# Scheduling and buffering of the inverse-transform row loads: earlier prefetch for every task, and the last task's extra sets placed in the idle forward buffers

A Trainium2 kernel in raw Bass, reviewed for correctness before it was run.

## The reference

~~~python
import numpy as np
import jax
import jax.numpy as jnp
def _softmax(x, axis=-1):
    return jax.nn.softmax(x, axis=axis)
def _gelu(x):
    return jax.nn.gelu(x, approximate=True)
def _silu(x):
    return jax.nn.silu(x)
def _sigmoid(x):
    return jax.nn.sigmoid(x)
def _layernorm(x, axis=-1, eps=1e-05):
    m = jnp.mean(x, axis=axis, keepdims=True)
    v = jnp.var(x, axis=axis, keepdims=True)
    return (x - m) / jnp.sqrt(v + eps)
def _scatter_add(tgt, idx, src, axis=0):
    return tgt.at[idx].add(src)
def _segment_sum(src, seg, n):
    return jax.ops.segment_sum(src, seg, n)
kernel_name = 'mk_conv_seq_d2_conv_nhwc768_r2_0c302d'
def setup_inputs(seed: int=0):
    np.random.seed(seed)
    _w = jnp.asarray
    def _rec_inputs():
        import jax
        import jax.numpy as jnp
        _gk = jax.random.key(seed)
        x = -2.692e-05 + 0.9999 * jax.random.normal(jax.random.fold_in(_gk, 1), (4, 45, 90, 384), jnp.float32)
        return x
    x = _rec_inputs()
    def _L0_conv_setup():
        import jax, jax.numpy as jnp
        import numpy as np
        NUM_BLOCKS = 8
        BLOCK = 48
        FACTOR = 1
        LAM = 0.01
        FRAC = 1.0
        SCALE = 0.02
        def _softshrink(v, lam):
            return jnp.where(v > lam, v - lam, jnp.where(v < -lam, v + lam, 0.0))
        key = jax.random.key(seed)
        k1, k2, k3, k4, k5 = jax.random.split(key, 5)
        B, H, W, C = (4, 45, 90, 384)
        x = jax.random.normal(k1, (B, H, W, C), jnp.float32)
        w1 = SCALE * jax.random.normal(k2, (2, NUM_BLOCKS, BLOCK, BLOCK * FACTOR), jnp.float32)
        b1 = SCALE * jax.random.normal(k3, (2, NUM_BLOCKS, BLOCK * FACTOR), jnp.float32)
        w2 = SCALE * jax.random.normal(k4, (2, NUM_BLOCKS, BLOCK * FACTOR, BLOCK), jnp.float32)
        b2 = SCALE * jax.random.normal(k5, (2, NUM_BLOCKS, BLOCK), jnp.float32)
        return {'x': x, 'w1': w1, 'b1': b1, 'w2': w2, 'b2': b2}
    _L0_conv_all = _L0_conv_setup()
    _L0_conv_in = {k: v for k, v in _L0_conv_all.items() if k in ('w1', 'b1', 'w2', 'b2')}
    del _L0_conv_all
    def _L1_conv_setup():
        import jax, jax.numpy as jnp
        import numpy as np
        NUM_BLOCKS = 8
        SPARSITY = 0.01
        HARD_FRAC = 1.0
        HSF = 1
        SCALE = 0.02
        def _softshrink(v, lam):
            return jnp.sign(v) * jnp.maximum(jnp.abs(v) - lam, 0.0)
        key = jax.random.key(seed)
        ks = jax.random.split(key, 5)
        B, H, W, C = (4, 45, 90, 384)
        nb, bs = (NUM_BLOCKS, C // NUM_BLOCKS)
        x = jax.random.normal(ks[0], (B, H, W, C), jnp.float32)
        w1 = SCALE * jax.random.normal(ks[1], (2, nb, bs, bs * HSF), jnp.float32)
        b1 = SCALE * jax.random.normal(ks[2], (2, nb, bs * HSF), jnp.float32)
        w2 = SCALE * jax.random.normal(ks[3], (2, nb, bs * HSF, bs), jnp.float32)
        b2 = SCALE * jax.random.normal(ks[4], (2, nb, bs), jnp.float32)
        return {'x': x, 'w1': w1, 'b1': b1, 'w2': w2, 'b2': b2}
    _L1_conv_all = _L1_conv_setup()
    _L1_conv_in = {k: v for k, v in _L1_conv_all.items() if k in ('w1', 'b1', 'w2', 'b2')}
    del _L1_conv_all
    return {'x': x, 'L0_conv_w1': _L0_conv_in['w1'], 'L0_conv_b1': _L0_conv_in['b1'], 'L0_conv_w2': _L0_conv_in['w2'], 'L0_conv_b2': _L0_conv_in['b2'], 'L1_conv_w1': _L1_conv_in['w1'], 'L1_conv_b1': _L1_conv_in['b1'], 'L1_conv_w2': _L1_conv_in['w2'], 'L1_conv_b2': _L1_conv_in['b2']}
def reference(x, L0_conv_w1, L0_conv_b1, L0_conv_w2, L0_conv_b2, L1_conv_w1, L1_conv_b1, L1_conv_w2, L1_conv_b2):
    import jax
    import jax.numpy as jnp
    def _L0_conv_ref(x, w1, b1, w2, b2):
        import jax, jax.numpy as jnp
        import numpy as np
        NUM_BLOCKS = 8
        BLOCK = 48
        FACTOR = 1
        LAM = 0.01
        FRAC = 1.0
        SCALE = 0.02
        def _softshrink(v, lam):
            return jnp.where(v > lam, v - lam, jnp.where(v < -lam, v + lam, 0.0))
        B, H, W, C = x.shape
        xf = x.astype(jnp.float32)
        f = jnp.fft.fft2(xf, axes=(1, 2), norm='ortho')
        Xh = f.real - f.imag
        Wf = W // 2 + 1
        Xh = Xh[:, :, :Wf, :].reshape(B, H, Wf, NUM_BLOCKS, BLOCK)
        total = H // 2 + 1
        kept = int(total * FRAC)
        lo, hi = (total - kept, min(total + kept, H))
        Xk = Xh[:, lo:hi, :kept]
        o1 = jax.nn.relu(jnp.einsum('bhwni,nio->bhwno', Xk, w1[0]) + b1[0])
        o2 = jnp.einsum('bhwni,nio->bhwno', o1, w2[0]) + b2[0]
        spec = jnp.zeros((B, H, Wf, NUM_BLOCKS, BLOCK), jnp.float32)
        spec = spec.at[:, lo:hi, :kept].set(_softshrink(o2, LAM))
        spec = spec.reshape(B, H, Wf, C).astype(jnp.complex64)
        y = jnp.fft.ifft2(spec, s=(H, W), axes=(1, 2), norm='ortho').real
        return y.astype(x.dtype) + x
    def _L1_conv_ref(x, w1, b1, w2, b2):
        import jax, jax.numpy as jnp
        import numpy as np
        NUM_BLOCKS = 8
        SPARSITY = 0.01
        HARD_FRAC = 1.0
        HSF = 1
        SCALE = 0.02
        def _softshrink(v, lam):
            return jnp.sign(v) * jnp.maximum(jnp.abs(v) - lam, 0.0)
        bias = x
        B, H, W, C = x.shape
        nb, bs = (NUM_BLOCKS, C // NUM_BLOCKS)
        Wh = W // 2 + 1
        xf = jnp.fft.rfft2(x.astype(jnp.float32), axes=(1, 2), norm='ortho')
        xf = xf.reshape(B, H, Wh, nb, bs)
        total_modes = H // 2 + 1
        kept_modes = int(total_modes * HARD_FRAC)
        r0 = total_modes - kept_modes
        r1 = min(total_modes + kept_modes, H)
        c1 = min(kept_modes, Wh)
        xs = xf[:, r0:r1, :c1]
        xr, xi = (jnp.real(xs), jnp.imag(xs))
        mm = lambda a, w: jnp.einsum('bhwni,nio->bhwno', a, w)
        o1r = jax.nn.relu(mm(xr, w1[0]) - mm(xi, w1[1]) + b1[0])
        o1i = jax.nn.relu(mm(xi, w1[0]) + mm(xr, w1[1]) + b1[1])
        o2r = _softshrink(mm(o1r, w2[0]) - mm(o1i, w2[1]) + b2[0], SPARSITY)
        o2i = _softshrink(mm(o1i, w2[0]) + mm(o1r, w2[1]) + b2[1], SPARSITY)
        z = jnp.zeros((B, H, Wh, nb, bs), jnp.complex64)
        z = z.at[:, r0:r1, :c1].set((o2r + 1j * o2i).astype(jnp.complex64))
        y = jnp.fft.irfft2(z.reshape(B, H, Wh, C), s=(H, W), axes=(1, 2), norm='ortho')
        return y.astype(x.dtype) + bias
    def _gn(v, G=32, eps=1e-05):
        B_, H_, W_, C_ = v.shape
        g = v.reshape(B_, H_, W_, G, C_ // G)
        m = jnp.mean(g, axis=(1, 2, 4), keepdims=True)
        s = jnp.var(g, axis=(1, 2, 4), keepdims=True)
        return ((g - m) / jnp.sqrt(s + eps)).reshape(v.shape)
    def _ln_c(v, eps=1e-06):
        m = jnp.mean(v, axis=-1, keepdims=True)
        s = jnp.var(v, axis=-1, keepdims=True)
        return (v - m) / jnp.sqrt(s + eps)
    def _ln_t(v, eps=1e-05):
        m = jnp.mean(v, axis=-1, keepdims=True)
        s = jnp.var(v, axis=-1, keepdims=True)
        return (v - m) / jnp.sqrt(s + eps)
    def _to_tokens(v):
        B_, H_, W_, C_ = v.shape
        return v.reshape(B_, H_ * W_, C_)
    def _from_tokens(t, like):
        return t.reshape(like.shape)
    x = _L0_conv_ref(x, L0_conv_w1, L0_conv_b1, L0_conv_w2, L0_conv_b2)
    x = _L1_conv_ref(x, L1_conv_w1, L1_conv_b1, L1_conv_w2, L1_conv_b2)
    return x
_drawn_inputs = setup_inputs
def setup_inputs(seed=0):
    import zlib
    import numpy as np
    out = dict(_drawn_inputs(seed))
    spreads = {}
    factors = {'L0_conv_w1': 8.0,
     'L0_conv_b1': 8.0,
     'L0_conv_w2': 8.0,
     'L0_conv_b2': 8.0,
     'L1_conv_w1': 4.64,
     'L1_conv_b1': 8.0,
     'L1_conv_w2': 3.845,
     'L1_conv_b2': 3.753}
    for name, (base, spread) in spreads.items():
        noise = np.random.default_rng([zlib.crc32(name.encode()), seed]).standard_normal(out[name].shape)
        drawn = base * np.exp(spread * noise) if base else spread * noise
        out[name] = jnp.asarray(drawn.astype(out[name].dtype))
    for name, factor in factors.items():
        out[name] = (out[name] * factor).astype(out[name].dtype)
    return out
~~~

## The kernel before

This version passed the check below.

~~~python
from contextlib import ExitStack
import numpy as np
import concourse.bass as bass
from concourse import mybir
F32 = mybir.dt.float32
ALU = mybir.AluOpType
ACT = mybir.ActivationFunctionType
B, H, W, C = 4, 45, 90, 384
KW, KWP = 23, 24
BS, NBLK = 48, 8
LAM = 0.01
HALVES = 2
HC = C // HALVES
TASKS = B * HALVES
STEP = 4
STEPS = -(-KW // STEP)
NSTEPS = TASKS * STEPS
GROUPS = -(-H // 4)
XCH = 8
NXC = -(-H // XCH)
IMGS, FS, BT, JR = 3, 4, 3, 3
LAST_POOL = (1, 4, 7, 10)
JSETS = [(0, 3), (3, 6), (6, 9), (9, 11), (11, 12)]
KH = [0] + [k for j in range(1, H // 2 + 1) for k in (j, H - j)]
def constants():
    norm = 1 / np.sqrt(H * W)
    w, kw, h, kh = np.arange(W), np.arange(KWP), np.arange(H), np.array(KH)
    parts = {}
    def put(name, rows, *at):
        full = np.zeros((128, rows.shape[1]))
        for a in at or (0,):
            full[a:a + rows.shape[0]] = rows
        parts[name] = full
    aw = 2 * np.pi * (np.outer(w, kw) % W) / W
    live = kw < KW
    put("w_fwd", np.concatenate([np.cos(aw) * live, -np.sin(aw) * live, np.zeros((W, 64 - 2 * KWP))], 1))
    ah = 2 * np.pi * (np.outer(h, kh) % H) / H
    co, si = np.cos(ah) * norm, np.sin(ah) * norm
    put("h_fwd", np.stack([np.concatenate([co, -si], 1), np.concatenate([si, co], 1)], 1).reshape(2 * H, 2 * H))
    put("h_inv_re", -np.concatenate([co.T, si.T], 1), 0, 64)
    put("h_inv_im", -np.concatenate([-si.T, co.T], 1), 0, 64)
    weight = np.where(kw == 0, 1.0, 2.0)[:KW, None]
    ai = aw.T[:KW]
    rows = np.stack([np.cos(ai) * weight, -np.sin(ai) * weight], 1).reshape(2 * KW, W)
    put("w_inv", np.concatenate([rows, np.zeros((2 * KW, 128 - W))], 1), 0, 64)
    put("ident", np.eye(128))
    sign = np.ones((128, 1))
    sign[BS:2 * BS] = -1
    put("sign", sign)
    lam = np.zeros((128, 1))
    lam[[BS, 64 + BS]] = LAM
    put("lam", lam)
    at, where = 0, {}
    for name, a in parts.items():
        where[name] = (at, a.shape[1])
        at += a.shape[1]
    return np.concatenate(list(parts.values()), 1).astype(np.float32), where
WCOLS = {"w10": HALVES * 2 * 64, "w20": HALVES * 2 * 64, "w1": 2 * HALVES * 2 * (2 * BS + 1), "w21": NBLK * 2 * BS,
         "bias0": HALVES * 2, "bias1": NBLK}
def weights(l0_w1, l0_b1, l0_w2, l0_b2, l1_w1, l1_b1, l1_w2, l1_b2):
    w = {n: np.zeros((128, m), np.float32) for n, m in WCOLS.items()}
    w10, w20 = w["w10"].reshape(128, HALVES, 2, 64), w["w20"].reshape(128, HALVES, 2, 64)
    w1, w21 = w["w1"].reshape(128, 2, HALVES * 2, 2 * BS + 1), w["w21"].reshape(128, NBLK, 2 * BS)
    bias0 = w["bias0"].reshape(128, HALVES, 2)
    bias0[:], w["bias1"][:] = 1.0, 1.0
    for n in range(NBLK):
        f, q, ab = n // 4, n // 2 % 2, n % 2
        w10[64 * ab:64 * ab + BS, f, q, 0:BS] = l0_w1[0, n]
        w20[64 * q:64 * q + BS, f, ab, 0:BS] = l0_w2[0, n]
        w20[64 * q + BS, f, ab, 0:BS] = l0_b2[0, n]
        bias0[64 * q:64 * q + BS, f, ab] = l0_b1[0, n]
        for i in range(2):
            w21[2 * BS, n, i * BS:(i + 1) * BS] = l1_b2[i, n]
            w["bias1"][i * BS:(i + 1) * BS, n] = l1_b1[i, n]
            for o in range(2):
                w1[64 * ab:64 * ab + BS, i, n // 2, o * BS:(o + 1) * BS] = l1_w1[i ^ o, n]
                w21[i * BS:(i + 1) * BS, n, o * BS:(o + 1) * BS] = l1_w2[i ^ o, n]
    return np.concatenate(list(w.values()), 1)
def kws(g):
    return min(STEP, KW - STEP * (g % STEPS))
def schedule():
    order = [("fwd", 0, g) for g in range(GROUPS)]
    order += [("load", 0), ("load", 1), ("a", 0), ("x", 0)]
    fwd, inv = [[] for _ in range(NSTEPS + 2)], [[] for _ in range(NSTEPS + 2)]
    for s in range(NSTEPS):
        t, i = divmod(s, STEPS)
        if 1 <= i < 4 and t + 1 < TASKS:
            fwd[s] = [("fwd", t + 1, 4 * (i - 1) + k) for k in range(4)]
        if i >= 3 and 0 < t < TASKS - 1:
            inv[s] = [("inv", t - 1, 3 * (i - 3) + k) for k in range(3)]
        if i == 0 and t > 1:
            inv[s] = [("inv", t - 2, 9 + k) for k in range(3)]
    held = [("inv", TASKS - 2, g) for g in range(GROUPS)]
    for s, n in ((NSTEPS - 2, 2), (NSTEPS - 1, 2), (NSTEPS, 3)):
        inv[s], held = held[:n], held[n:]
    for s in range(NSTEPS + 2):
        t, i = divmod(s, STEPS)
        if s + 2 < NSTEPS:
            order.append(("load", s + 2))
        if 0 < s <= NSTEPS:
            order.append(("c1", s - 1))
        order += inv[s][0:1]
        if s > 1:
            order.append(("e", s - 2))
        order += inv[s][1:2]
        if s < NSTEPS:
            order.append(("c0", s))
        if 0 < s <= NSTEPS:
            order.append(("d1", s - 1))
        if s < NSTEPS:
            order.append(("d0", s))
        if s < 3:
            order.append(("x", 2 * s + 1))
        order += fwd[s][0:2]
        if s + 1 < NSTEPS:
            order.append(("a", s + 1))
        if i == 2 and 0 < t < TASKS:
            order += [("rows", t - 1, j) for j in range(JR)]
        order += fwd[s][2:4]
        if s < 2:
            order.append(("x", 2 * s + 2))
        if 0 < s <= NSTEPS:
            order.append(("t", s - 1))
        order += inv[s][2:3]
    order += held
    order += [("rows", TASKS - 1, j) for j in range(JR)]
    order += [("inv", TASKS - 1, g) for g in range(GROUPS)]
    return order
def spectral_layers(nc, x, wts, const, out, where):
    ctx = ExitStack()
    with ctx:
        sb = lambda name, shape: ctx.enter_context(nc.sbuf_tensor(name, shape, F32))
        sem = lambda name: ctx.enter_context(nc.semaphore(name))
        scr_f = [nc.dram_tensor(f"scr_f{t}", (H, 2, KWP, HC), F32, kind="Internal").ap() for t in range(TASKS)]
        scr_i = [nc.dram_tensor(f"scr_i{t}", (KWP, 2, H, HC), F32, kind="Internal").ap() for t in range(TASKS)]
        img = [sb(f"img{k}", [128, H, HC]) for k in range(IMGS)]
        cst = sb("cst", [128, const.shape[1]])
        K = {n: cst[:, a:a + m] for n, (a, m) in where.items()}
        wt = sb("wt", [128, sum(WCOLS.values())])
        at, V = 0, {}
        for n, m in WCOLS.items():
            V[n] = wt[:, at:at + m]
            at += m
        w10 = [V["w10"].rearrange("p (f q o) -> p f q o", f=HALVES, q=2), sb("w10_neg", [128, HALVES, 2, 64])]
        w20 = V["w20"].rearrange("p (f q o) -> p f q o", f=HALVES, q=2)
        w1 = V["w1"].rearrange("p (r n o) -> p r n o", r=2, n=HALVES * 2)
        w21 = V["w21"].rearrange("p (n o) -> p n o", n=NBLK)
        bias0, bias1 = V["bias0"].rearrange("p (f q) -> p f q", f=HALVES), V["bias1"]
        fs = [sb(f"fs{k}", [128, 2 * HC]) for k in range(FS)]
        bt = [sb(f"bt{k}", [128, STEP * HC + 16]) for k in range(BT)]
        xs = [sb(f"xs{k}", [128, 2, STEP, 2 * H]) for k in range(2)]
        o10 = sb("o10", [128, 2, STEP * H])
        p0 = sb("p0", [128, 2, STEP * H])
        ev = sb("ev", [128, 2, H])
        nt = [sb(f"nt{k}", [128, 2, STEP, 64]) for k in range(2)]
        o11 = sb("o11", [128, 4, STEP, 64])
        p1 = sb("p1", [128, 2, 2 * HC])
        ns = sb("ns", [128, 2, 4, 2, BS])
        et = [sb(f"et{k}", [128, STEP, HC]) for k in range(2)]
        jr = [sb(f"jr{k}", [128, 3, 2 * HC]) for k in range(JR)]
        ps = ctx.enter_context(nc.psum_tensor("ps", [128, 8, 512], F32))
        P0, P1, P2, P3 = 0, 2, 4, 6
        c_ld = sem("const_loaded")
        w_ld = sem("weights_loaded")
        y_last = sem("y_of_last_task_stored")
        i_act, i_pool = sem("last_inv_copied_act"), sem("last_inv_added_pool")
        w_ok = sem("weights_ready")
        pads = sem("pads_cleared")
        x_clr = [sem(f"x{k}_spare_rows_cleared") for k in range(IMGS)]
        x_odd = sem("x0_odd_chunks_spare_rows_cleared")
        j_clr = sem("inverse_rows_spare_cleared")
        x_ld = [[sem(f"x{k}_{c}_loaded") for c in range(NXC)] for k in range(IMGS)]
        x_first = [[sem(f"x{k}_{c}_first_loaded") for c in range(NXC)] for k in range(2)]
        y_st = [[sem(f"y{k}_{c}_stored") for c in range(NXC)] for k in range(IMGS)]
        f_mm, f_cp = sem("fwd_product"), sem("fwd_copied")
        f_st = [sem(f"f{k}_stored") for k in range(FS)]
        b_ld = [sem(f"b{k}_loaded") for k in range(BT)]
        a_mm, a_act, a_dve = sem("a_product"), sem("a_copied_act"), sem("a_copied_dve")
        c0_mm, c0_act, c0_dve = sem("c0_product"), sem("c0_relu_act"), sem("c0_relu_dve")
        d0_mm, d0_p, d0_ss, d0_ev, d0_sym, re_ok = (sem("d0_product"), sem("d0_clipped"), sem("d0_shrunk"), sem("d0_kw0_shrunk"),
                                                  sem("d0_kw0_even"), sem("re_added"))
        c1_mm, c1_act, c1_dve = sem("c1_product"), sem("c1_relu_act"), sem("c1_relu_dve")
        d1_mm, d1_p, d1_ss = sem("d1_product"), sem("d1_clipped"), sem("d1_shrunk")
        t_mm, t_add = sem("t_product"), sem("t_added")
        e_mm, e_act, e_dve = sem("e_product"), sem("e_copied_act"), sem("e_copied_dve")
        e_st = [sem(f"e{k}_stored") for k in range(2)]
        j_ld = [sem(f"j{k}_loaded") for k in range(JR)]
        i_mm, i_add = sem("inv_product"), sem("inv_added")
        order = schedule()
        NT = NSTEPS
        jset = {g: j for j, (a, b) in enumerate(JSETS) for g in range(a, b)}
        def bank_of(t, j):
            n = t * len(JSETS) + j
            return n % JR, n // JR
        def set_dmas(j):
            return 1 if JSETS[j][0] == GROUPS - 1 else 2
        def rows_landed(t, j):
            k, _ = bank_of(t, j)
            n = t * len(JSETS) + j
            return sum(16 * set_dmas(m % len(JSETS)) for m in range(k, n + 1, JR))
        def f_dmas(g):
            return 1 if g == GROUPS - 1 else 2
        def f_stored(t, g):
            n = t * GROUPS + g
            return sum(16 * f_dmas(m % GROUPS) for m in range(n % FS, n + 1, FS))
        def hrows(g):
            return 4 * g, min(4 * g + 4, H)
        def x_loaded(t, c):
            k, used = t % IMGS, t // IMGS
            if k < 2:
                return (x_ld[k][c], 16 * used) if used else (x_first[k][c], 16)
            return x_ld[k][c], 16 * (used + 1)
        def last_added(g):
            if g in LAST_POOL:
                return i_pool, LAST_POOL.index(g) + 1
            return i_add, (TASKS - 1) * GROUPS + len([m for m in range(g + 1) if m not in LAST_POOL])
        def block_no(t, n):
            return 4 * (t % HALVES) + n
        block = ctx.enter_context(nc.Block())
        @block.sync
        def _(sp):
            sp.dma_start(cst[:, :], const).then_inc(c_ld, 16)
            for kind, *what in order:
                if kind == "fwd":
                    t, g = what
                    n, (h0, h1) = t * GROUPS + g, hrows(g)
                    k = n % FS
                    sp.wait_ge(f_cp, n + 1)
                    for r in range(f_dmas(g)):
                        a, b = h0 + 2 * r, min(h0 + 2 * r + 2, h1)
                        sp.dma_start(scr_f[t][a:b].rearrange("h e k c -> (e k) h c"),
                                     fs[k][64 * r:64 * r + 2 * KWP, 0:(b - a) * HC].rearrange("q (h c) -> q h c", c=HC)).then_inc(f_st[k], 16)
                if kind == "load":
                    s, = what
                    t, i = divmod(s, STEPS)
                    if i == 0:
                        for g in range(GROUPS - FS, GROUPS):
                            sp.wait_ge(f_st[(t * GROUPS + g) % FS], f_stored(t, g))
                    if s < BT:
                        sp.wait_ge(pads, 1 + s)
                    if s >= BT:
                        sp.wait_ge(a_mm, 2 * (s - BT + 1))
                    rows = scr_f[t].rearrange("h e k c -> (h e) k c")[:, STEP * i:STEP * i + kws(s), :]
                    sp.dma_start(bt[s % BT][0:2 * H, 0:kws(s) * HC].rearrange("p (k c) -> p k c", c=HC), rows).then_inc(b_ld[s % BT], 16)
                if kind == "e":
                    s, = what
                    t, i = divmod(s, STEPS)
                    sp.wait_ge(e_act, s + 1)
                    sp.wait_ge(e_dve, s + 1)
                    sp.dma_start(scr_i[t][STEP * i:STEP * i + STEP].rearrange("k e h c -> (e h) k c"),
                                 et[s % 2][0:2 * H, :, :]).then_inc(e_st[s % 2], 16)
                if kind == "rows" or (kind == "inv" and what[1] in (2, 5)):
                    t, j = what if kind == "rows" else (what[0], jset[what[1]] + JR)
                    k, used = bank_of(t, j)
                    if j == 0:
                        for e in range(2):
                            sp.wait_ge(e_st[(t * STEPS + STEPS - 1 - e) % 2], 16 * ((t * STEPS + STEPS - 1 - e) // 2 + 1))
                    if not used:
                        sp.wait_ge(j_clr, j + 1)
                    if used:
                        m = t * len(JSETS) + j - JR
                        sp.wait_ge(i_mm, m // len(JSETS) * GROUPS + JSETS[m % len(JSETS)][1])
                    g0, g1 = JSETS[j]
                    rows = scr_i[t].rearrange("k e h c -> (k e) h c")
                    if g0 == GROUPS - 1:
                        sp.dma_start(jr[k][0:2 * KWP, 0, 0:HC], rows[:, 4 * g0, :]).then_inc(j_ld[k], 16)
                    else:
                        four = rows[:, 4 * g0:4 * g1, :].rearrange("q (g r s) c -> q g r (s c)", r=2, s=2)
                        for r in range(2):
                            sp.dma_start(jr[k][64 * r:64 * r + 2 * KWP, 0:g1 - g0, :], four[:, :, r, :]).then_inc(j_ld[k], 16)
                if kind == "inv" and what[0] == TASKS - 1:
                    g, (h0, h1), (b, f) = what[1], hrows(what[1]), divmod(TASKS - 1, HALVES)
                    sp.wait_ge(*last_added(g))
                    sp.dma_start(out[b, h0:h1, :, f * HC:(f + 1) * HC].rearrange("h w c -> w h c"), img[(TASKS - 1) % IMGS][0:W, h0:h1, :]).then_inc(y_last, 16)
            sp.wait_ge(y_last, 16 * GROUPS)
        @block.gpsimd
        def _(pool):
            for c in range(1, NXC, 2):
                nc.gpsimd.memset(img[0][64:128, c * XCH:min(c * XCH + XCH, H), :], 0.0).then_inc(x_odd, 1)
            pool.wait_ge(x_odd, NXC // 2)
            for t in bt:
                nc.gpsimd.memset(t[:], 0.0).then_inc(pads, 1)
            for t in (o11, *nt, ns):
                nc.gpsimd.memset(t[:], 0.0).then_inc(pads, 1)
            pool.wait_ge(pads, 7)
            for k in (1, 2):
                nc.gpsimd.memset(img[k][64:128, :, :], 0.0).then_inc(x_clr[k], 1)
                pool.wait_ge(x_clr[k], 1)
            def refill(t, c):
                k, t1 = t % IMGS, t + IMGS
                if t1 < TASKS:
                    r0, r1 = c * XCH, min(c * XCH + XCH, H)
                    b, f = divmod(t1, HALVES)
                    pool.wait_ge(y_st[k][c], 16 * (t // IMGS + 1))
                    pool.dma_start(img[k][0:W, r0:r1, :], x[b, r0:r1, :, f * HC:(f + 1) * HC].rearrange("h w c -> w h c")).then_inc(x_ld[k][c], 16)
            for kind, *what in order:
                if kind == "d0":
                    s, = what
                    pool.wait_ge(a_act, s + 1)
                    pool.wait_ge(a_dve, s + 1)
                    pool.wait_ge(d0_ss, 2 * s + 2)
                    pool.wait_ge(d0_sym, 2 * (s // STEPS + 1))
                    re = xs[s % 2][:, :, 0:kws(s), 0:H]
                    nc.gpsimd.tensor_tensor(re, re, nt[s % 2][:, :, 0:kws(s), 0:H], ALU.subtract).then_inc(re_ok, 1)
                    if s < NXC:
                        r0, r1 = s * XCH, min(s * XCH + XCH, H)
                        pool.dma_start(img[2][0:W, r0:r1, :], x[1, r0:r1, :, 0:HC].rearrange("h w c -> w h c")).then_inc(x_ld[2][s], 16)
                if kind == "inv" and what[0] < TASKS - 1 and (what[1] % 2 == 1 or what[1] == GROUPS - 1):
                    t, g = what
                    c, k, (b, f) = g // 2, t % IMGS, divmod(t, HALVES)
                    r0, r1 = c * XCH, min(c * XCH + XCH, H)
                    pool.wait_ge(i_add, t * GROUPS + g + 1)
                    pool.dma_start(out[b, r0:r1, :, f * HC:(f + 1) * HC].rearrange("h w c -> w h c"), img[k][0:W, r0:r1, :]).then_inc(y_st[k][c], 16)
                    if c > 0:
                        refill(t, c - 1)
                if kind == "inv" and what[0] == TASKS - 1 and what[1] in LAST_POOL:
                    t, g = what
                    n, (h0, h1) = LAST_POOL.index(g), hrows(g)
                    pool.wait_ge(i_act, n + 1)
                    y = img[t % IMGS][0:W, h0:h1, :].rearrange("p (r s) c -> p r (s c)", r=2)
                    nc.gpsimd.tensor_tensor(y, p1[0:W], y, ALU.add).then_inc(i_pool, 1)
                if kind == "load" and what[0] % STEPS == 3 and what[0] // STEPS >= 2:
                    refill(what[0] // STEPS - 2, NXC - 1)
            for t in range(TASKS - IMGS, TASKS - 1):
                for c in range(NXC):
                    pool.wait_ge(y_st[t % IMGS][c], 16 * (t // IMGS + 1))
        @block.scalar
        def _(act):
            for c in range(NXC):
                r0, r1 = c * XCH, min(c * XCH + XCH, H)
                act.wait_ge(x_odd if c % 2 else x_clr[0], c // 2 + 1)
                act.dma_start(img[0][0:W, r0:r1, :], x[0, r0:r1, :, 0:HC].rearrange("h w c -> w h c")).then_inc(x_first[0][c], 16)
            act.dma_start(wt[:, :], wts).then_inc(w_ld, 16)
            for kind, *what in order:
                if kind == "fwd" and what[0] > 0:
                    t, g = what
                    n, (h0, h1) = t * GROUPS + g, hrows(g)
                    k, rows, cols = n % FS, (112, 2 * KWP)[g == GROUPS - 1], min(2, h1 - h0) * HC
                    if n >= FS:
                        act.wait_ge(f_st[k], f_stored((n - FS) // GROUPS, (n - FS) % GROUPS))
                    act.wait_ge(f_mm, n + 1)
                    nc.scalar.activation(fs[k][0:rows, 0:cols], ps[0:rows, P3 + g % 2, 0:cols], ACT.Copy).then_inc(f_cp, 1)
                if kind == "x":
                    c, = what
                    r0, r1 = c * XCH, min(c * XCH + XCH, H)
                    act.wait_ge(x_clr[1], 1)
                    act.dma_start(img[1][0:W, r0:r1, :], x[0, r0:r1, :, HC:2 * HC].rearrange("h w c -> w h c")).then_inc(x_first[1][c], 16)
                if kind == "a":
                    s, = what
                    act.wait_ge(a_mm, 2 * s + 1)
                    nc.scalar.activation(xs[s % 2][:, 0, 0:kws(s), :], ps[:, P0, 0:kws(s) * 2 * H].rearrange("p (k m) -> p k m", m=2 * H), ACT.Copy).then_inc(a_act, 1)
                if kind == "c0":
                    s, = what
                    if s == 0:
                        act.wait_ge(w_ld, 16)
                    act.wait_ge(c0_mm, s + 1)
                    nc.scalar.activation(o10[:, 0, 0:kws(s) * H], ps[:, P1, 0:kws(s) * H], ACT.Relu,
                                         bias=bias0[:, s // STEPS % HALVES, 0:1]).then_inc(c0_act, 1)
                if kind == "d0":
                    s, = what
                    act.wait_ge(d0_mm, s + 1)
                    nc.scalar.activation(p0[:, :, 0:kws(s) * H], ps[:, P1:P1 + 2, 0:kws(s) * H], ACT.Relu).then_inc(d0_p, 1)
                if kind == "c1":
                    s, = what
                    n = kws(s) * H
                    for q in range(2):
                        b = block_no(s // STEPS, 2 * q)
                        act.wait_ge(c1_mm, 2 * s + 2)
                        nc.scalar.activation(o11[0:2 * BS + 1, 2 * q, 0:kws(s), 0:H],
                                             ps[0:2 * BS + 1, P2, q * STEP * H:q * STEP * H + n].rearrange("p (k m) -> p k m", m=H), ACT.Relu, bias=bias1[0:2 * BS + 1, b:b + 1]).then_inc(c1_act, 1)
                if kind == "d1":
                    s, = what
                    for p in range(2):
                        rows = 64 + H if 2 * p + 2 <= kws(s) else H
                        act.wait_ge(d1_mm, 2 * s + p + 1)
                        nc.scalar.activation(p1[0:rows, p, :], ps[0:rows, P2 + p, 0:2 * HC], ACT.Relu).then_inc(d1_p, 1)
                if kind == "e":
                    s, = what
                    if s >= 2:
                        act.wait_ge(e_st[s % 2], 16 * (s // 2))
                    act.wait_ge(e_mm, s + 1)
                    nc.scalar.activation(et[s % 2][0:2 * H, 0::2, :], ps[0:2 * H, P0, 0:2 * HC].rearrange("p (k c) -> p k c", c=HC), ACT.Copy).then_inc(e_act, 1)
                if kind == "inv" and what[0] == TASKS - 1 and what[1] in LAST_POOL:
                    t, g = what
                    n, B0 = LAST_POOL.index(g), 2 * (g % 4)
                    act.wait_ge(i_mm, t * GROUPS + g + 1)
                    act.wait_ge(d1_ss, 2 * NT)
                    if n > 0:
                        act.wait_ge(i_pool, n)
                    nc.scalar.activation(p1[0:W], ps[0:W, B0:B0 + 2, 0:2 * HC], ACT.Copy).then_inc(i_act, 1)
        @block.vector
        def _(dve):
            for c in range(0, NXC, 2):
                nc.vector.memset(img[0][64:128, c * XCH:min(c * XCH + XCH, H), :], 0.0).then_inc(x_clr[0], 1)
            for t in jr:
                nc.vector.memset(t[:], 0.0).then_inc(j_clr, 1)
            for kind, *what in order:
                if kind == "fwd" and what[0] == 0:
                    t, g = what
                    h0, h1 = hrows(g)
                    k, rows, cols = g % FS, (112, 2 * KWP)[g == GROUPS - 1], min(2, h1 - h0) * HC
                    if g >= FS:
                        dve.wait_ge(f_st[k], f_stored(0, g - FS))
                    dve.wait_ge(f_mm, g + 1)
                    nc.vector.tensor_copy(fs[k][0:rows, 0:cols], ps[0:rows, P3 + g % 2, 0:cols]).then_inc(f_cp, 1)
                if kind == "load" and what[0] == 0:
                    dve.wait_ge(c_ld, 16)
                    dve.wait_ge(w_ld, 16)
                    nc.vector.tensor_scalar(w10[1][:], w10[0], -1.0, None, ALU.mult).then_inc(w_ok, 1)
                    v = w20[:, :, :, 0:BS].rearrange("p f n o -> p (f n) o")
                    nc.vector.tensor_scalar(v, v, K["lam"], 0.5, ALU.add, ALU.mult).then_inc(w_ok, 1)
                    v = w1[0:112, 1, :, 0:BS]
                    nc.vector.tensor_scalar(v, v, -1.0, None, ALU.mult).then_inc(w_ok, 1)
                    v = w21[0:2 * BS, :, 0:BS]
                    nc.vector.tensor_scalar(v, v, K["sign"][0:2 * BS, :], None, ALU.mult).then_inc(w_ok, 1)
                    v = w21[2 * BS:2 * BS + 1, :, :]
                    nc.vector.tensor_scalar(v, v, LAM, None, ALU.add).then_inc(w_ok, 1)
                    dve.wait_ge(w_ok, 5)
                if kind == "a":
                    s, = what
                    dve.wait_ge(a_mm, 2 * s + 2)
                    nc.vector.tensor_copy(xs[s % 2][:, 1, 0:kws(s), :], ps[:, P0 + 1, 0:kws(s) * 2 * H].rearrange("p (k m) -> p k m", m=2 * H)).then_inc(a_dve, 1)
                if kind == "c0":
                    s, = what
                    dve.wait_ge(c0_mm, s + 1)
                    nc.vector.tensor_scalar(o10[:, 1, 0:kws(s) * H], ps[:, P1 + 1, 0:kws(s) * H],
                                            bias0[:, s // STEPS % HALVES, 1:2], 0.0, ALU.add, ALU.max).then_inc(c0_dve, 1)
                if kind == "d0":
                    s, = what
                    n, t0, even = kws(s), nt[s % 2], s % STEPS == 0
                    dve.wait_ge(d0_p, s + 1)
                    for q in range(2):
                        if even:
                            nc.vector.scalar_tensor_tensor(out=ev[:, q, :], in0=p0[:, q, 0:H], scalar=LAM, in1=ps[:, P1 + q, 0:H],
                                                           op0=ALU.min, op1=ALU.subtract).then_inc(d0_ev, 1)
                        k0 = int(even)
                        nc.vector.scalar_tensor_tensor(out=t0[:, q, k0:n, 0:H], in0=p0[:, q, k0 * H:n * H].rearrange("p (k m) -> p k m", m=H), scalar=LAM,
                                                       in1=ps[:, P1 + q, k0 * H:n * H].rearrange("p (k m) -> p k m", m=H),
                                                       op0=ALU.min, op1=ALU.subtract).then_inc(d0_ss, 1)
                    if even:
                        dve.wait_ge(d0_ev, 2 * (s // STEPS + 1))
                        one, two = (ev[:, :, k:H:2].unsqueeze(3).to_broadcast([128, 2, H // 2, 2]) for k in (1, 2))
                        nc.vector.tensor_tensor(t0[:, :, 0, 1:H].rearrange("p q (j r) -> p q j r", r=2), one, two, ALU.add).then_inc(d0_sym, 1)
                        nc.vector.tensor_tensor(t0[:, :, 0, 0:1], ev[:, :, 0:1], ev[:, :, 0:1], ALU.add).then_inc(d0_sym, 1)
                if kind == "c1":
                    s, = what
                    n = kws(s) * H
                    for q in range(2):
                        b = block_no(s // STEPS, 2 * q + 1)
                        dve.wait_ge(c1_mm, 2 * s + 2)
                        nc.vector.tensor_scalar(o11[0:2 * BS + 1, 2 * q + 1, 0:kws(s), 0:H],
                                                ps[0:2 * BS + 1, P2 + 1, q * STEP * H:q * STEP * H + n].rearrange("p (k m) -> p k m", m=H),
                                                bias1[0:2 * BS + 1, b:b + 1], 0.0, ALU.add, ALU.max).then_inc(c1_dve, 1)
                if kind == "d1":
                    s, = what
                    for p in range(2):
                        rows = 64 + H if 2 * p + 2 <= kws(s) else H
                        dve.wait_ge(d1_p, 2 * s + p + 1)
                        nc.vector.scalar_tensor_tensor(out=ns[0:rows, p].rearrange("p n r c -> p (n r c)"), in0=p1[0:rows, p, :], scalar=2 * LAM,
                                                       in1=ps[0:rows, P2 + p, 0:2 * HC], op0=ALU.min, op1=ALU.subtract).then_inc(d1_ss, 1)
                if kind == "t":
                    s, = what
                    dve.wait_ge(t_mm, s + 1)
                    for p in range(2):
                        rows = 64 + H if 2 * p + 2 <= kws(s) else H
                        v = ns[0:rows, p, :, 0, :]
                        nc.vector.tensor_tensor(v, ps[0:rows, P1, 256 * p:256 * p + 256].rearrange("p (n c) -> p n c", c=64)[:, :, 0:BS], v, ALU.add).then_inc(t_add, 1)
                if kind == "e":
                    s, = what
                    n = kws(s) // 2
                    if s >= 2:
                        dve.wait_ge(e_st[s % 2], 16 * (s // 2))
                    dve.wait_ge(e_mm, s + 1)
                    nc.vector.tensor_copy(et[s % 2][0:2 * H, 1:2 * n:2, :], ps[0:2 * H, P0 + 1, 0:n * HC].rearrange("p (k c) -> p k c", c=HC)).then_inc(e_dve, 1)
                if kind == "inv" and (what[0] < TASKS - 1 or what[1] not in LAST_POOL):
                    t, g = what
                    h0, h1 = hrows(g)
                    B0 = P3 if t < TASKS - 1 else 2 * (g % 4)
                    dve.wait_ge(i_mm, t * GROUPS + g + 1)
                    y = img[t % IMGS][0:W, h0:h1, :]
                    if h1 - h0 == 4:
                        y, p = y.rearrange("p (r s) c -> p r (s c)", r=2), ps[0:W, B0:B0 + 2, 0:2 * HC]
                    else:
                        y, p = y.rearrange("p h c -> p (h c)"), ps[0:W, B0, 0:HC]
                    nc.vector.tensor_tensor(y, p, y, ALU.add).then_inc(i_add, 1)
        @block.tensor
        def _(pe):
            mm = nc.tensor.matmul
            pe.wait_ge(c_ld, 16)
            tenant = [[], []]
            def vacate(bank):
                for sem_, n in tenant[bank]:
                    pe.wait_ge(sem_, n)
            for kind, *what in order:
                if kind == "fwd":
                    t, g = what
                    h0, h1 = hrows(g)
                    if g % 2 == 0:
                        pe.wait_ge(*x_loaded(t, g // 2))
                    vacate(g % 2)
                    for r in range(f_dmas(g)):
                        a, b = h0 + 2 * r, min(h0 + 2 * r + 2, h1)
                        last = mm(ps[64 * r:64 * r + 64, P3 + g % 2, 0:(b - a) * HC], K["w_fwd"],
                                  img[t % IMGS][:, a:b, :].rearrange("p h c -> p (h c)"), start=True, stop=True)
                    last.then_inc(f_mm, 1)
                    tenant[g % 2] = [(f_cp, t * GROUPS + g + 1)]
                if kind == "inv":
                    t, g = what
                    j = jset[g]
                    k, _ = bank_of(t, j)
                    if g == JSETS[j][0]:
                        pe.wait_ge(j_ld[k], rows_landed(t, j))
                    at = g - JSETS[j][0]
                    if t < TASKS - 1:
                        B0 = P3
                        vacate(0)
                        vacate(1)
                    else:
                        B0 = 2 * (g % 4)
                        if g < 4:
                            pe.wait_ge(i_add, t * GROUPS)
                            pe.wait_ge(t_add, 2 * NT)
                            pe.wait_ge(d0_ss, 2 * NT)
                            pe.wait_ge(e_act, NT)
                            pe.wait_ge(e_dve, NT)
                        elif g - 4 in LAST_POOL:
                            pe.wait_ge(i_act, LAST_POOL.index(g - 4) + 1)
                        else:
                            pe.wait_ge(*last_added(g - 4))
                    h0, h1 = hrows(g)
                    for r in range((h1 - h0 + 1) // 2):
                        n = min(2, h1 - h0 - 2 * r) * HC
                        last = mm(ps[:, B0 + r, 0:n], K["w_inv"][64 * r:64 * r + 64, :], jr[k][64 * r:64 * r + 64, at, 0:n], start=True, stop=True)
                    last.then_inc(i_mm, 1)
                    tenant[0] = tenant[1] = [(i_add, t * GROUPS + g + 1)]
                if kind == "a":
                    s, = what
                    if s >= 3:
                        pe.wait_ge(e_act, s - 2)
                        pe.wait_ge(e_dve, s - 2)
                    pe.wait_ge(b_ld[s % BT], 16 * (s // BT + 1))
                    for q in range(2):
                        for k in range(kws(s)):
                            for ab in range(2):
                                at = k * HC + (2 * q + ab) * BS
                                last = mm(ps[64 * ab:64 * ab + 64, P0 + q, k * 2 * H:(k + 1) * 2 * H], bt[s % BT][:, at:at + 64],
                                          K["h_fwd"], start=True, stop=True)
                        last.then_inc(a_mm, 1)
                if kind == "c0":
                    s, = what
                    n, f, xt = kws(s) * H, s // STEPS % HALVES, xs[s % 2]
                    if s == 0:
                        pe.wait_ge(w_ok, 5)
                    pe.wait_ge(a_act, s + 1)
                    pe.wait_ge(a_dve, s + 1)
                    if s > 0:
                        pe.wait_ge(d0_ss, 2 * s)
                    if s > 1:
                        pe.wait_ge(t_add, 2 * s - 2)
                    for im in range(2):
                        for ab in range(2):
                            for q in range(2):
                                k = slice(64 * ab, 64 * ab + 64)
                                last = mm(ps[64 * q:64 * q + 64, P1 + ab, 0:n], w10[im][k, f, q, :], xt[k, q, 0:kws(s), im * H:(im + 1) * H],
                                          start=im == 0, stop=im == 1)
                    last.then_inc(c0_mm, 1)
                if kind == "d0":
                    s, = what
                    n, f = kws(s) * H, s // STEPS % HALVES
                    pe.wait_ge(c0_act, s + 1)
                    pe.wait_ge(c0_dve, s + 1)
                    for q in range(2):
                        for ab in range(2):
                            k = slice(64 * q, 64 * q + 64)
                            last = mm(ps[64 * ab:64 * ab + 64, P1 + q, 0:n], w20[k, f, ab, :], o10[k, ab, 0:n], start=True, stop=True)
                    last.then_inc(d0_mm, 1)
                if kind == "c1":
                    s, = what
                    n, f, xt = kws(s) * H, s // STEPS % HALVES, xs[s % 2]
                    pe.wait_ge(re_ok, s + 1)
                    if s > 0:
                        pe.wait_ge(d1_ss, 2 * s)
                    for q in range(2):
                        for im in range(2):
                            for ab in range(2):
                                k = slice(64 * ab, 64 * ab + 64)
                                last = mm(ps[0:2 * BS + 1, P2 + ab, q * STEP * H:q * STEP * H + n], w1[k, im, 2 * f + q, :],
                                          xt[k, q, 0:kws(s), im * H:(im + 1) * H], start=im == 0, stop=im == 1)
                        last.then_inc(c1_mm, 1)
                if kind == "d1":
                    s, = what
                    if s == 0:
                        pe.wait_ge(pads, 7)
                    pe.wait_ge(c1_act, 2 * s + 2)
                    pe.wait_ge(c1_dve, 2 * s + 2)
                    for p in range(2):
                        kw = min(2, kws(s) - 2 * p)
                        rows = 64 + H if kw == 2 else H
                        for b in range(4):
                            last = mm(ps[0:rows, P2 + p, b * 2 * BS:(b + 1) * 2 * BS],
                                      o11[:, b, 2 * p:2 * p + kw, :].rearrange("p k m -> p (k m)")[:, 0:rows],
                                      w21[:, block_no(s // STEPS, b), :], start=True, stop=True)
                        last.then_inc(d1_mm, 1)
                if kind == "t":
                    s, = what
                    pe.wait_ge(d1_ss, 2 * s + 2)
                    if s + 1 < NT:
                        pe.wait_ge(d0_ss, 2 * s + 4)
                    for p in range(2):
                        kw = min(2, kws(s) - 2 * p)
                        rows = 64 + H if kw == 2 else H
                        for q in range(2):
                            last = nc.tensor.transpose(ps[0:rows, P1, 256 * p + 128 * q:256 * p + 128 * q + 128],
                                                       nt[s % 2][:, q, 2 * p:2 * p + kw, :].rearrange("p k m -> p (k m)")[:, 0:rows], K["ident"])
                    last.then_inc(t_mm, 1)
                if kind == "e":
                    s, = what
                    if s + 2 < NT:
                        pe.wait_ge(a_act, s + 3)
                        pe.wait_ge(a_dve, s + 3)
                    pe.wait_ge(t_add, 2 * s + 2)
                    for p in range(2):
                        for im in range(2):
                            for r in range(min(2, kws(s) - 2 * p)):
                                k = slice(64 * r, 64 * r + 64)
                                last = mm(ps[0:2 * H, P0 + r, p * HC:(p + 1) * HC], K[("h_inv_re", "h_inv_im")[im]][k, :],
                                          ns[k, p, :, im, :], start=im == 0, stop=im == 1)
                    last.then_inc(e_mm, 1)
            pe.wait_ge(*last_added(GROUPS - 1))
            pe.wait_ge(i_pool, len(LAST_POOL))
    return nc
def kernel(**inputs):
    import concourse.bacc as bacc
    from concourse.bass_utils import run_bass_kernel_spmd
    nc = bacc.Bacc("TRN2", target_bir_lowering=False, num_devices=1)
    const, where = constants()
    arrays, args = {}, []
    arrays["x"] = np.ascontiguousarray(inputs["x"])
    arrays["weights"] = weights(*(np.asarray(inputs[f"L{l}_conv_{n}"]) for l in range(2) for n in ("w1", "b1", "w2", "b2")))
    arrays["const"] = const
    for name, a in arrays.items():
        args.append(nc.dram_tensor(name, a.shape, mybir.dt.from_np(a.dtype), kind="ExternalInput").ap())
    out = nc.dram_tensor("y", (B, H, W, C), F32, kind="ExternalOutput").ap()
    spectral_layers(nc, *args, out, where)
    r = run_bass_kernel_spmd(nc, [arrays], core_ids=[0])
    return r.results[0]["y"]
~~~

## The change

The inverse W transform reads its rows from DRAM scratch in five sets per task, through a ring of three SBUF banks. The change asks for the first three sets of a task one step earlier, right after that task's last spectral store is queued. For the last task, where nothing is left to hide the loads, all five sets are queued at once. Sets 3 and 4 land in `bt[0]` and `bt[1]`, free once the last forward H product has run, so they need not wait for a ring bank.

~~~diff
--- before.py
+++ after.py
@@ -113,18 +113,18 @@
             order.append(("x", 2 * s + 1))
         order += fwd[s][0:2]
         if s + 1 < NSTEPS:
             order.append(("a", s + 1))
-        if i == 2 and 0 < t < TASKS:
+        if i == 1 and 0 < t < TASKS:
             order += [("rows", t - 1, j) for j in range(JR)]
         order += fwd[s][2:4]
         if s < 2:
             order.append(("x", 2 * s + 2))
         if 0 < s <= NSTEPS:
             order.append(("t", s - 1))
         order += inv[s][2:3]
     order += held
-    order += [("rows", TASKS - 1, j) for j in range(JR)]
+    order += [("rows", TASKS - 1, j) for j in range(len(JSETS))]
     order += [("inv", TASKS - 1, g) for g in range(GROUPS)]
     return order
 def spectral_layers(nc, x, wts, const, out, where):
     ctx = ExitStack()
@@ -197,8 +197,12 @@
         def rows_landed(t, j):
             k, _ = bank_of(t, j)
             n = t * len(JSETS) + j
             return sum(16 * set_dmas(m % len(JSETS)) for m in range(k, n + 1, JR))
+        def set_rows(t, j):
+            if t == TASKS - 1 and j >= JR:
+                return bt[j - JR][:, 0:(JSETS[j][1] - JSETS[j][0]) * 2 * HC].rearrange("p (g c) -> p g c", c=2 * HC)
+            return jr[bank_of(t, j)[0]]
         def f_dmas(g):
             return 1 if g == GROUPS - 1 else 2
         def f_stored(t, g):
             n = t * GROUPS + g
@@ -248,27 +252,29 @@
                     sp.wait_ge(e_act, s + 1)
                     sp.wait_ge(e_dve, s + 1)
                     sp.dma_start(scr_i[t][STEP * i:STEP * i + STEP].rearrange("k e h c -> (e h) k c"),
                                  et[s % 2][0:2 * H, :, :]).then_inc(e_st[s % 2], 16)
-                if kind == "rows" or (kind == "inv" and what[1] in (2, 5)):
+                if kind == "rows" or (kind == "inv" and what[0] < TASKS - 1 and what[1] in (2, 5)):
                     t, j = what if kind == "rows" else (what[0], jset[what[1]] + JR)
                     k, used = bank_of(t, j)
                     if j == 0:
                         for e in range(2):
                             sp.wait_ge(e_st[(t * STEPS + STEPS - 1 - e) % 2], 16 * ((t * STEPS + STEPS - 1 - e) // 2 + 1))
                     if not used:
                         sp.wait_ge(j_clr, j + 1)
-                    if used:
+                    if t == TASKS - 1 and j >= JR:
+                        sp.wait_ge(a_mm, 2 * NT)
+                    elif used:
                         m = t * len(JSETS) + j - JR
                         sp.wait_ge(i_mm, m // len(JSETS) * GROUPS + JSETS[m % len(JSETS)][1])
                     g0, g1 = JSETS[j]
                     rows = scr_i[t].rearrange("k e h c -> (k e) h c")
                     if g0 == GROUPS - 1:
-                        sp.dma_start(jr[k][0:2 * KWP, 0, 0:HC], rows[:, 4 * g0, :]).then_inc(j_ld[k], 16)
+                        sp.dma_start(set_rows(t, j)[0:2 * KWP, 0, 0:HC], rows[:, 4 * g0, :]).then_inc(j_ld[k], 16)
                     else:
                         four = rows[:, 4 * g0:4 * g1, :].rearrange("q (g r s) c -> q g r (s c)", r=2, s=2)
                         for r in range(2):
-                            sp.dma_start(jr[k][64 * r:64 * r + 2 * KWP, 0:g1 - g0, :], four[:, :, r, :]).then_inc(j_ld[k], 16)
+                            sp.dma_start(set_rows(t, j)[64 * r:64 * r + 2 * KWP, 0:g1 - g0, :], four[:, :, r, :]).then_inc(j_ld[k], 16)
                 if kind == "inv" and what[0] == TASKS - 1:
                     g, (h0, h1), (b, f) = what[1], hrows(what[1]), divmod(TASKS - 1, HALVES)
                     sp.wait_ge(*last_added(g))
                     sp.dma_start(out[b, h0:h1, :, f * HC:(f + 1) * HC].rearrange("h w c -> w h c"), img[(TASKS - 1) % IMGS][0:W, h0:h1, :]).then_inc(y_last, 16)
@@ -529,9 +535,9 @@
                             pe.wait_ge(*last_added(g - 4))
                     h0, h1 = hrows(g)
                     for r in range((h1 - h0 + 1) // 2):
                         n = min(2, h1 - h0 - 2 * r) * HC
-                        last = mm(ps[:, B0 + r, 0:n], K["w_inv"][64 * r:64 * r + 64, :], jr[k][64 * r:64 * r + 64, at, 0:n], start=True, stop=True)
+                        last = mm(ps[:, B0 + r, 0:n], K["w_inv"][64 * r:64 * r + 64, :], set_rows(t, j)[64 * r:64 * r + 64, at, 0:n], start=True, stop=True)
                     last.then_inc(i_mm, 1)
                     tenant[0] = tenant[1] = [(i_add, t * GROUPS + g + 1)]
                 if kind == "a":
                     s, = what
~~~

## The check

The check is the build for the chip, then a run in the instruction-level simulator with its race detector on. The run must end, and the outputs must be finite and agree with the reference within bounds. The ways it can end:

A. it passes
B. a data race: two accesses to the same memory (SBUF, PSUM or DRAM) that nothing orders, a PSUM bank conflict among them
C. a semaphore race: a wait that different increments can meet, or an increment or clear that is not ordered with a wait and can change what the wait sees
D. deadlock or hang: instructions wait on each other for ever, whether the build finds the cycle, the simulator stops, or the run times out
E. NaN or inf turns up in an output or on the way
F. wrong values: finite, but they differ from the reference by more than the check allows
G. a read of memory that was never written or still holds another tile's data, or an access out of bounds
H. the build refuses the kernel: no space, an operand or instruction that the hardware rules do not allow, or a check of the builder such as low-precision accumulation
I. the chip stops the program with an error

## The review, before the run

**Earlier `rows` (`if i == 1 and 0 < t < TASKS`).** At step 6t+1 the order has already placed `("e", s - 2)`, which is e(6t-1), the last step of task t-1. The `e_st` waits for j == 0 therefore concern stores already queued on SP. Ring reuse needs sets 2, 3 and 4 of task t-2, whose last groups 9..11 sit at step 6t, before the new place. For t = 1, `used` is 0 and `j_clr` guards the banks. There is no cycle and no unguarded overwrite.

**Reuse of `bt`.** The last readers of `bt[0]` and `bt[1]` are `a` of steps 45 and 46. `a_mm` rises twice per step, so `sp.wait_ge(a_mm, 2 * NT)` waits for 96, which covers all 48 steps. The earlier loads are ordered through PE's `b_ld` waits. No load follows. Safe.

**Shapes.** Set 3 needs 2·384 = 768 columns and `bt` has 784. Set 4 needs 384. The matmul indexes `at` = 0 or 1 in set 3 and 0 in set 4, matching the DMA destination.

**Spare rows.** In `jr`, rows 48..63 and 112..127 are zero. In `bt`, rows 48..63 keep old forward data and rows 112..127 keep the memset zeros. The rows of `w_inv` at 46..63 and 110..127 are zero, and the old data is finite, so they contribute 0. No NaN and no unwritten read.

**PSUM and output.** Bank rotation for the last task, `i_act`, `i_pool`, `last_added` and the stores are untouched. Numerics do not change.

**`j_ld` for the last task: the least trustworthy place.** The data buffer of sets 3 and 4 moved, but their semaphore did not. `k` still comes from `bank_of`, and the DMAs still end in `.then_inc(j_ld[k], 16)`. For t = 7:

- j=0: n=35, `j_ld[2]`, wait value 352
- j=1: n=36, `j_ld[0]`, wait value 384
- j=2: n=37, `j_ld[1]`
- j=3: n=38, `j_ld[2]`, wait value 384
- j=4: n=39, `j_ld[0]`, wait value 400

Before the change, set 3 waited for `i_mm` of set 0. PE had then already passed its wait on `j_ld[2]` before set 3 could increment it.

Now `if t == TASKS - 1 and j >= JR: sp.wait_ge(a_mm, 2 * NT)` replaces that gate, and `a_mm` says nothing about set 0. SP queues all nine DMAs of sets 0..4 without waiting for PE to observe any of them.

PE's first wait for task 7 is `pe.wait_ge(j_ld[k], rows_landed(t, j))`, which asks for 352 on `j_ld[2]`. The count before set 0 is 320. Set 0's two DMAs bring 32, but set 3's two DMAs bring another 32 and may be in flight at the same time. One set 0 DMA plus one set 3 DMA also reaches 352, while half of `jr[2]` is unwritten by the new load.

The same holds on `j_ld[0]`. The wait for 384 needs both DMAs of set 1, but set 4's 16 can stand in for one of them.

Sharing the SP queue does not help. The Trainium skill's "DMA: Bandwidth & Descriptors" page says completion is not FIFO per issuing engine, and that two in-flight DMAs on one semaphore can satisfy a wait too early. Elsewhere the kernel keeps this rule: `f_st`, `b_ld`, `e_st` and `y_st` each gate the next increment behind a wait on the previous one. The two halves of a single set share a semaphore, but only their total is awaited.

A simulator that finishes the queue in order would give right numbers, so the values alone may look fine. The race detector should object to the ambiguous wait. It could instead report the fault as a data race on `jr[2]`. Separate semaphores for the two `bt` sets would remove it.

Chances: A 13%, B 7%, C 76%, D 1%, E 0.5%, F 1%, G 0.5%, H 0.5%, I 0.5%.

Forecast: C.

## The result

The version failed with a semaphore race.

~~~text
SemaphoreRace: SP (I-729) increments semaphore 196:j2_loaded from 352 to 368 and is not ordered after PE (I-7760)'s wait for it >= 352, which can be met by SP (I-720) (incremented it to 336), SP (I-721) (incremented it to 352) and also by SP (I-721) (incremented it to 352) and this update: on hardware the wait may pass after either.
~~~

## The repair

A later version passed the same check. Against the failing version:

~~~diff
--- before.py
+++ after.py
@@ -185,6 +185,7 @@
         e_mm, e_act, e_dve = sem("e_product"), sem("e_copied_act"), sem("e_copied_dve")
         e_st = [sem(f"e{k}_stored") for k in range(2)]
         j_ld = [sem(f"j{k}_loaded") for k in range(JR)]
+        j_tail = [sem(f"last_set{j}_loaded") for j in range(JR, len(JSETS))]
         i_mm, i_add = sem("inv_product"), sem("inv_added")
         order = schedule()
         NT = NSTEPS
@@ -256,6 +257,7 @@
                 if kind == "rows" or (kind == "inv" and what[0] < TASKS - 1 and what[1] in (2, 5)):
                     t, j = what if kind == "rows" else (what[0], jset[what[1]] + JR)
                     k, used = bank_of(t, j)
+                    landed = j_tail[j - JR] if t == TASKS - 1 and j >= JR else j_ld[k]
                     if j == 0:
                         for e in range(2):
                             sp.wait_ge(e_st[(t * STEPS + STEPS - 1 - e) % 2], 16 * ((t * STEPS + STEPS - 1 - e) // 2 + 1))
@@ -269,11 +271,11 @@
                     g0, g1 = JSETS[j]
                     rows = scr_i[t].rearrange("k e h c -> (k e) h c")
                     if g0 == GROUPS - 1:
-                        sp.dma_start(set_rows(t, j)[0:2 * KWP, 0, 0:HC], rows[:, 4 * g0, :]).then_inc(j_ld[k], 16)
+                        sp.dma_start(set_rows(t, j)[0:2 * KWP, 0, 0:HC], rows[:, 4 * g0, :]).then_inc(landed, 16)
                     else:
                         four = rows[:, 4 * g0:4 * g1, :].rearrange("q (g r s) c -> q g r (s c)", r=2, s=2)
                         for r in range(2):
-                            sp.dma_start(set_rows(t, j)[64 * r:64 * r + 2 * KWP, 0:g1 - g0, :], four[:, :, r, :]).then_inc(j_ld[k], 16)
+                            sp.dma_start(set_rows(t, j)[64 * r:64 * r + 2 * KWP, 0:g1 - g0, :], four[:, :, r, :]).then_inc(landed, 16)
                 if kind == "inv" and what[0] == TASKS - 1:
                     g, (h0, h1), (b, f) = what[1], hrows(what[1]), divmod(TASKS - 1, HALVES)
                     sp.wait_ge(*last_added(g))
@@ -515,7 +517,10 @@
                     j = jset[g]
                     k, _ = bank_of(t, j)
                     if g == JSETS[j][0]:
-                        pe.wait_ge(j_ld[k], rows_landed(t, j))
+                        if t == TASKS - 1 and j >= JR:
+                            pe.wait_ge(j_tail[j - JR], 16 * set_dmas(j))
+                        else:
+                            pe.wait_ge(j_ld[k], rows_landed(t, j))
                     at = g - JSETS[j][0]
                     if t < TASKS - 1:
                         B0 = P3
~~~

## Which parts matter

Each of these was run through the same check:

- only the part of the repair at lines 188 to 188 (from `i_mm, i_add = sem("inv_product"), sem("inv_added")`) of the failing version: failed with a semaphore race, as before
- the repair without its part at lines 272 to 272 (from `sp.dma_start(set_rows(t, j)[0:2 * KWP, 0, 0:HC], rows[:, 4 * g0, :]).t`) of the failing version: failed with a semaphore race, as before
- the repair without its part at lines 276 to 276 (from `sp.dma_start(set_rows(t, j)[64 * r:64 * r + 2 * KWP, 0:g1 - g0, :], fo`) of the failing version: failed with a semaphore race, as before
- the repair without its part at lines 518 to 518 (from `pe.wait_ge(j_ld[k], rows_landed(t, j))`) of the failing version: deadlocked ("DeadlockException: Deadlock detected! / simulate(): machine quiescent with 8 timeline(s) still parked — deadlock: /   core 0 I-1173: parked on SemWait { wait: SyncWait { sync_type: semaphore, id: 103, ant_name: Some("last_inv_copied_act"), wait_mode: sem_ge_imm, wait_value: Some(4), wait_reg: None }, receive_overhead_ns: 35 }")

## Why

**The fault.** In the last task, sets 3 and 4 move to `bt[0]` and `bt[1]`, but their completions still count on the ring's semaphores through `.then_inc(j_ld[k], 16)`. Their old gate, an `i_mm` wait, is replaced by `sp.wait_ge(a_mm, 2 * NT)`.

**The arithmetic.** For t = 7, set 0 is n = 35, which maps to `j_ld[2]`. Over n = 2, 5, ..., 35 there are twelve sets, two of them with a single DMA, so `rows_landed(7, 0)` is 12·32 − 2·16 = 352. The count before set 0 is 320.

Set 0's two DMAs raise it to 336 and 352. Set 3 is n = 38, also on `j_ld[2]`, and its first DMA raises it from 352 to 368. These are the values in the message for I-720, I-721 and I-729. From 320, the 352 can come from set 0's two DMAs, or from one of them plus set 3's first.

**Why nothing orders them.** Before the change, set 3 waited for `i_mm` ≥ 7·12 + 3 = 87, which is set 0's last product. PE issues that product after its wait for 352, so the increment came after the wait.

After the change, the strongest PE progress SP has seen when it issues set 3 is `i_mm` ≥ 84, from set 2's gate. That is the last product of task 6, which precedes PE's wait for set 0 in PE's program. The `a_mm` wait adds no ordering: `a` of step 47 comes before its `e`, whose store SP has already awaited at j == 0.

Set 4 repeats the pattern on `j_ld[0]`. Set 1 needs 384 there, from 352, and set 4's 16 can stand in for half of set 1.

**The repair.** `j_tail` gives sets 3 and 4 a semaphore each. `landed` directs their DMAs to it, and PE waits for `16 * set_dmas(j)`, which is 32 and 16. In the last task only set 0 then increments `j_ld[2]` and only set 1 increments `j_ld[0]`, so those waits have one meaning. Each new semaphore has one wait, for its whole total. This is a cure: PE can no longer read a set on another set's completion.

**The runs of parts.**
- The declaration alone changes no increment, and the race remains.
- Without the set 4 increment (line 272) a semaphore race remains. Its message is not printed; by the counts, `j_ld[0]` is the one left. So the collision on set 3 is not the only one.
- Without the increment of the two-DMA sets (line 276) a semaphore race remains, by the counts on `j_ld[2]`.
- Without the new PE wait (line 518) the run deadlocks. At group 9, PE waits for `j_ld[2]` ≥ 384, but set 3 now counts on `j_tail[0]` and the ring stays at 352. Group 10's product comes later in PE's program. ACT's copy of group 10 waits for that product, and Pool's `pool.wait_ge(i_act, n + 1)` with n = 3 waits for the copy. That is the parked wait for `last_inv_copied_act` at 4.

The `landed` line was not left out on its own (not run).

**Not part of the fault.** The repair keeps the move to `i == 1`, the queuing of all five sets, `set_rows`, the use of `bt` and the `a_mm` gate, and it passes.

**Not settled.** The failing run stopped at the race, so whether its outputs would have been right is not shown. Restoring a gate on set 0's products before set 3, and one on set 1's products before set 4, would also order the increments, at the cost of the early load; that was not run.

## On a chip

It could do harm on a chip. The Trainium skill's page "DMA: Bandwidth & Descriptors" says that DMAs of one issuing engine need not complete in order and reports a wait passing early when two in flight share a semaphore; PE could then multiply rows of `jr[2]` or `jr[0]` that still hold task 6's data and give wrong output without an error. No run shown was on a chip, so how often it would happen is unknown.

## The review in hindsight

The review was right in cause, semaphore and letter. The deciding step was to separate the buffer from its counter: "The data buffer of sets 3 and 4 moved, but their semaphore did not." It then computed 320 and 352 and asked which DMAs could make up the difference. The tool's message has the same 352, and its 336 after set 0's first DMA fits the 320. It also found the second collision on `j_ld[0]`, which the run without line 272 supports, and proposed the separate semaphores that the repair uses.

One step was thinner than the rest. It said that `a_mm` tells nothing about set 0, but sets 0 to 2 in the last task also pass `i_mm` waits, for 81, 83 and 84. These had to be ruled out too. They reach no further than task 6's products, which PE issues before its wait for 352, so the conclusion stands.

## What to carry to other kernels

When a change moves a transfer to a new buffer and drops the wait that protected the old one, check whether that wait also ordered the semaphore's increments against earlier waits on it. For each wait, add up every increment that could be in flight from the count before it; if a later transfer's share can replace an earlier one's, give the later transfer its own semaphore or order it behind the wait. Move increments and waits together: here, redirecting the increments without the PE wait deadlocked.
